# A change to a kernel

A Trainium2 kernel in raw Bass. Each change is traced through the code before it is run; then its result is given, and at the end why.

## The inputs

From the reference program:

~~~python
kernel_name = 'mk_gnn_preln_d2_gnn_r64_59b6d0'
~~~

The reference program's inputs, by name, type and shape:

~~~text
x: float32 [100000, 64]
src: int32 [50000]
dst: int32 [50000]
edge_attr_32: float32 [50000, 32]
L0_gnn_u: float32 [16, 1]
L0_gnn_W1: float32 [97, 128]
L0_gnn_b1: float32 [128]
L0_gnn_W2: float32 [128, 64]
L0_gnn_b2: float32 [64]
L1_gnn_W: float32 [64, 64]
L1_gnn_b: float32 [64]
~~~

## The kernel

This version passes the check below. Parts that the changes do not touch are left out, as marked.

~~~python
from contextlib import ExitStack
import concourse.bass as bass
from concourse import mybir
F32 = mybir.dt.float32
I32 = mybir.dt.int32
U32 = mybir.dt.uint32
BF16 = mybir.dt.bfloat16
F16 = mybir.dt.float16
ALU = mybir.AluOpType
ACT = mybir.ActivationFunctionType
AX = mybir.AxisListType
P = 128
N = 100000
E = 50000
FE = 32
D = 64
HID = 128
EPS = 1e-5
COLS = 512
POS = P * COLS
BT = 4
BLK = BT * P
BLOCKS = -(-E // BLK)
PAIRS = BLOCKS // 2
STEP = 1024
UNIT = 128
PER = 8
WP = 112
CONST = (125, 122)
# ... lines 30 to 35 stand in the diff
PAD = GROUPS * UNIT
DUMMY = STEP
ROWS = BLOCKS * STEP + DUMMY
# ... lines 39 to 44 left out
XRING = 8
HRING = 2
RRING = 4
# ... lines 48 to 64 stand in the diff
        def ps(name, shape):
            return ctx.enter_context(nc.psum_tensor(name, shape, F32))
        def sem(name):
            return ctx.enter_context(nc.semaphore(name))
        def several(name, k):
            return [sem(f"{name}_{b_}") for b_ in range(k)]
        def two(name):
            return several(name, 2)
        ident = sb("ident", [P, P])
        one = sb("one", [P, P])
        one_b = sb("one_b", [P, P], BF16)
        pos_i = sb("pos_i", [P, COLS], I32)
        pos_f = sb("pos_f", [P, COLS])
        next_pos = sb("next_pos", [P, COLS])
        low_i = sb("low_i", [P, COLS], I32)
        dummy_f = sb("dummy_f", [P, COLS])
        prow_i = sb("prow_i", [P, P], I32)
        flip = sb("flip", [P, 7, P])
        psign_i = sb("psign_i", [P, 1], I32)
# ... lines 84 to 92 stand in the diff
        limit_i = sb("limit_i", [1, GROUPS], I32)
        limit = sb("limit", [1, GROUPS])
        pad_rec = sb("pad_rec", [P, DUMMY // P * D])
# ... lines 96 to 102 left out
        b_bc = sb("b_bc", [P, D])
# ... lines 104 to 109 left out
        mask = [sb(f"mask{s}", [P, 1]) for s in range(2)]
# ... lines 111 to 128 left out
        side_out = sb("side_out", [P, 2])
        side_in = sb("side_in", [P, 2])
        row_f = sb("row_f", [1, P])
# ... lines 132 to 139 stand in the diff
        gi = [sb(f"gi{s}", [P, COLS], I32) for s in range(2)]
        share = sb("share", [P, COLS])
        sx = sb("sx", [P, COLS], I32)
        rn = [sb(f"rn{s}", [P, COLS]) for s in range(2)]
        low_node_i = sb("low_node_i", [P, 2], I32)
        low_node = sb("low_node", [P, 1])
        bound = sb("bound", [P, SPAN])
        bound_u = sb("bound_u", [P, SPAN])
# ... lines 148 to 154 stand in the diff
        start_row = [sb(f"start_row{s}", [1, GROUPS], I32) for s in range(2)]
        start_f = sb("start_f", [1, GROUPS])
        wrong = sb("wrong", [P, 6])
        wrong1 = sb("wrong1", [P, 1])
        fast = sb("fast", [1, 1], I32)
        xa = [sb(f"xa{b_}", [P, BT, D]) for b_ in range(XRING)]
        source_i = sb("source_i", [P, BT], I32)
        stage_i = sb("stage_i", [P, BT], I32)
        c_rows = [sb(f"c_rows{b_}", [96, 2 * BLK]) for b_ in range(2)]
# ... lines 164 to 174 stand in the diff
        mv = [sb(f"mv{b_}", [P, BT, 2]) for b_ in range(2)]
        sd = [sb(f"sd{b_}", [P, BT]) for b_ in range(2)]
        rstd = [sb(f"rstd{b_}", [P, BT]) for b_ in range(2)]
        nmr = [sb(f"nmr{b_}", [P, BT]) for b_ in range(2)]
        hn = [sb(f"hn{b_}", [P, BT, D]) for b_ in range(2)]
        agg = [sb(f"agg{b_}", [P, 2 * P]) for b_ in range(2)]
        whole = sb("whole", [P, BT, D])
        part = sb("part", [P, BT, D])
        gagg = sb("gagg", [D + 1, BLK])
        p_g = [ps(f"p_g{b_}", [P, BLK]) for b_ in range(2)]
        p_z = [ps(f"p_z{b_}", [P, BLK]) for b_ in range(2)]
        p_m = [ps(f"p_m{b_}", [P, BLK]) for b_ in range(2)]
# ... lines 187 to 193 left out
        s_pool = sem("pool_step")
# ... lines 195 to 207 left out
        s_base = sem("starts_summed")
# ... lines 209 to 212 left out
        s_tail = sem("tail_filled")
# ... lines 214 to 222 left out
        s_wts = sem("weights_ready")
        pool_blocks = sem("pool_blocks")
        pe_blocks = sem("pe_blocks")
# ... lines 226 to 237 stand in the diff
        d_in = [two(f"dense_in{s}") for s in range(2)]
        d_out = [several(f"dense_out{s}", ORING) for s in range(2)]
        stat_ok, var_ok, sd_ok, rstd_ok = sem("stat_ok"), sem("var_ok"), sem("sd_ok"), sem("rstd_ok")
# ... lines 241 to 264 left out
        def win_count(k):
            return sum(16 * PER // (2 if j < BLOCKS else 1) for j in range(k % WRING, k + 1, WRING))
        def delta(k):
            side, n = divmod(k, BLOCKS)
            return p_d[side][n % len(p_d[side])][:, 0:BT * D].rearrange("p (t d) -> p t d", d=D)
        high_half = [t[:, :, :].rearrange("p t d -> p (t d)").bitcast(BF16).rearrange("p (t d w) -> p t d w", t=BT, w=2)[:, :, :, 1] for t in rest]
        rec_words, win_words = [words(t) for t in rec], [words(t) for t in win]
        def rows_of(table, side, k):
            at = table[STEP * 2 * k:STEP * (2 * k + 2), :]
            if side == 0:
                return at.rearrange("(b p t) d -> p b (t d)", b=2, p=P)
            return at.rearrange("(s p) d -> p s d", p=P)
        def looped_rows(table, m):
            return table[bass.ds(STEP * m, STEP), :].rearrange("(q p t) d -> p q (t d)", p=P, t=2)
        def buf_rows(tile, b_=0):
            return tile[:, b_, :].rearrange("p (q r) -> p q r", q=4)
        def pair_rows(tile, side):
            if side == 0:
# ... lines 283 to 289 stand in the diff
            sp.wait_ge(s_pad, 1)
            full = HALF_E // COLS
            for h in range(2):
# ... lines 293 to 296 left out
            for to, of in ((0, 0), (1, 2), (2, 1)):
                sp.dma_start(w1_s[FE * to:FE * (to + 1), :], W1[FE * of:FE * (of + 1), :]).then_inc(s_w, 16)
# ... lines 299 to 305 left out
            sp.dma_start(b_bc[:, :], b.partition_broadcast(P)).then_inc(s_w, 16)
# ... lines 307 to 309 left out
            for t, a in ((dn_i, dst), (ds_i, src)):
                sp.dma_start(t[0:full, :], as_rows(a[0:full * COLS])).then_inc(s_dstl, 16)
                sp.dma_start(t[full:full + 1, 0:E - full * COLS], as_row(a[full * COLS:E])).then_inc(s_dstl, 16)
            sp.dma_start(pair[0:full - 1, :], as_rows(dst[COLS - 1:COLS - 1 + (full - 1) * COLS])[:, 0:2]).then_inc(s_dstl, 16)
# ... lines 314 to 320 stand in the diff
                sp.wait_ge(s_row, nth)
                sp.dma_start(as_rows(rows_src[r]), tile[:, :]).then_inc(s_rw, 16)
            store_row(0, tm, 1)
# ... lines 324 to 326 left out
            def windows(side, m):
                g = BLOCKS * side + m
                starts = start_row[side][0:1, PER * m:PER * (m + 1) if side == 0 else PER * m + PER // 2]
                _, at = nc.values_load_multi_w_load_instructions(starts, engines=[mybir.EngineType.SP], min_val=0, max_val=E,
                                                                 skip_runtime_bounds_check_because="each start is a count of rows, lowered to its limit on the chip")
                for n in range(AHEAD + 1) if m == 0 else [min(m + AHEAD, BLOCKS - 1)]:
                    stored = BLOCKS * side + n
                    sp.wait_ge(rec_out[stored % RRING], 16 * (stored // RRING + 1))
                if g >= WRING:
                    sp.wait_ge(expanded, g - WRING + 1)
                for q in range(PER // 2):
                    if side == 0:
# ... lines 339 to 345 stand in the diff
                if side == 0 and k == PAIRS - 1:
                    sp.dma_start(din[k % 2][:, 0, :], x[STEP * 2 * k:STEP * (2 * k + 1), :].rearrange("(p t) d -> p (t d)", p=P)).then_inc(d_in[side][k % 2], 16)
                    sp.dma_start(din[k % 2][0:(N - STEP * (2 * k + 1)) // 8, 1, :], x[STEP * (2 * k + 1):N, :].rearrange("(p t) d -> p (t d)", t=8)).then_inc(d_in[side][k % 2], 16)
# ... lines 349 to 353 left out
            for k in range(2):
                for r in range(3):
                    sp.dma_start(c_rows[k][FE * r:FE * (r + 1), :],
                                 rows_src[r, 2 * BLK * k:2 * BLK * (k + 1)].partition_broadcast(FE)).then_inc(rows_in[k], 16)
            for n in range(BLOCKS + SRC_PUT + 2):
                if n == SRC_WIN:
                    sp.wait_ge(s_preset, WRING)
                    sp.wait_ge(s_tail, 64)
                    sp.wait_ge(s_start, 1)
                if (n - SRC_HOT) % 2 == 0 and valid(n - SRC_HOT):
                    load_dense(0, (n - SRC_HOT) // 2, x)
                if valid(n - SRC_WIN):
                    windows(0, n - SRC_WIN)
                if (n - SRC_PUT) % 2 == 0 and valid(n - SRC_PUT):
                    store_dense(0, (n - SRC_PUT) // 2, T)
            for b_ in range(ORING):
                sp.wait_ge(d_out[0][b_], 16 * ((PAIRS - 1 - b_) // ORING + 1))
# ... lines 371 to 376 stand in the diff
                    if (n - DST_HOT) % 2 == 0 and valid(n - DST_HOT):
                        load_dense(1, (n - DST_HOT) // 2, T)
                    if (n - DST_PUT) % 2 == 0 and valid(n - DST_PUT):
                        store_dense(1, (n - DST_PUT) // 2, out)
                for b_ in range(ORING):
                    sp.wait_ge(d_out[1][b_], 16 * ((PAIRS - 1 - b_) // ORING + 1))
            with sp.Else():
                def dense(side, table, to):
                    def step(n):
# ... lines 386 to 392 left out
                        sp.dma_start(looped_rows(to, n), buf_rows(dout[0])).then_inc(g_dense_out[side], 16)
# ... lines 394 to 398 left out
                def load_records(side):
                    with nc.sync.Fori(0, BLOCKS) as n:
                        if side == 0:
                            sp.dma_start(rec[0][:, :, :].rearrange("p t r -> p (t r)"),
                                         recs[side][bass.ds(BLK * n, BLK), :].rearrange("(p t) r -> p (t r)", t=BT)).then_inc(g_row_in[side], 16)
                        else:
                            sp.dma_start(rec[0][:, :, 0:D], recs[side][bass.ds(BLK * n, BLK), 0:D].rearrange("(p t) d -> p t d", t=BT)).then_inc(g_row_in[side], 16)
                        sp.wait_ge(g_sent[side], 16 * BT * (n + 1))
                        sp.sem_inc(sp_steps, 1)
                for slot in range(RRING):
                    sp.wait_ge(rec_out[slot], 16 * ((BLOCKS - 1 - slot) // RRING + 1))
# ... lines 410 to 422 left out
                with nc.sync.Fori(0, BLOCKS) as n:
                    sp.dma_start(c_rows[0][0:D, 0:BLK], rows_dst[0, bass.ds(BLK * n, BLK)].partition_broadcast(D)).then_inc(g_c, 16)
                    sp.wait_ge(g_rec, n + 1)
                    sp.dma_start(recs[1][bass.ds(BLK * n, BLK), 0:D].rearrange("(p t) d -> p t d", t=BT), whole[:, :, :]).then_inc(g_stored, 16)
# ... lines 427 to 430 left out
        def _(pool):
            g = nc.gpsimd
            step = [0]
            def link(ins):
                step[0] += 1
                ins.then_inc(s_pool, 1)
                pool.wait_ge(s_pool, step[0])
            link(g.iota(pos_i[:, :], [[1, COLS]], base=0, channel_multiplier=COLS))
            link(g.iota(psign_i[:, :], [[1, 1]], base=0, channel_multiplier=1))
            link(g.iota(prow_i[:, :], [[1, P]], base=0, channel_multiplier=0))
            for m in range(7):
                g.iota(flip[:, m, :].bitcast(I32), [[2 ** (6 - m), P]], base=64, channel_multiplier=0).then_inc(s_flip, 1)
            pool.wait_ge(s_flip, 7)
            link(g.memset(dn_i[:, :], PAD))
            g.memset(ds_i[:, :], 0).then_inc(s_dpad, 1)
            pool.wait_ge(s_dpad, 1)
# ... lines 447 to 452 stand in the diff
            link(g.tensor_copy(limit[:, :], limit_i[:, :]))
            link(g.iota(base_i[:, :], [[1, GROUPS]], base=0, channel_multiplier=0))
            link(g.tensor_copy(group_of[:, :], base_i[:, :]))
            link(g.tensor_scalar(span_f[:, :], prow_i[:, 0:SPAN], 0.5, None, ALU.add))
# ... lines 457 to 460 left out
            link(g.memset(pad_rec[:, :], -1.0))
            link(g.memset(gagg[D:D + 1, :], 1.0))
            link(g.memset(wd[:, :, :], 0.0))
            for t in rec:
                link(g.memset(t[:, :, :], 0.0))
            link(g.memset(ident[:, :], 0.0))
            link(g.memset(less[:, 0:1], 0.0))
            g.affine_select(out=ident[:, :], in_=ident[:, :], compare_op=ALU.not_equal, fill=1.0, base=0,
                                 pattern=[[-1, P]], channel_multiplier=1).then_inc(s_const, 1)
# ... lines 470 to 475 left out
            g.tensor_copy(ds_f[:, :], ds_i[:, :]).then_inc(s_dplane, 1)
            pool.wait_ge(s_dplane, 1)
            pool.wait_ge(s_bound, 1)
            for k in range(SPAN):
                link(g.tensor_scalar(above[:, k, :], group_of[:, :], bound_u[:, k:k + 1], None, ALU.is_gt))
            pool.wait_ge(s_signs, SPAN)
            link(g.tensor_scalar(less[:, 1:SPAN + 1], signs[:, :], 0.5, COLS / 2, ALU.mult, ALU.add))
            g.tensor_tensor(in_group[:, :], less[:, 1:SPAN + 1], less[:, 0:SPAN], ALU.subtract).then_inc(s_above, 1)
            pool.wait_ge(s_near, 1)
            link(g.tensor_tensor(over2[:, :], limit[:, :], start_f[:, :], ALU.subtract))
            link(g.tensor_scalar(over[:, :], over2[:, :], 0.0, None, ALU.max))
            link(g.tensor_tensor(over[:, :], limit[:, :], over[:, :], ALU.subtract))
            link(g.tensor_copy(start_row[1][:, :], over[:, :]))
            link(g.tensor_scalar(over2[:, :], over2[:, :], 0.0, None, ALU.is_lt))
            link(g.tensor_tensor(over[:, 0:LAST], start_f[:, 1:LAST + 1], start_f[:, 0:LAST], ALU.subtract))
# ... lines 491 to 501 stand in the diff
                pool.wait_ge(s_preset, r + 1)
            def gather_attr(n):
                if n >= XRING:
                    pool.wait_ge(turned, n - XRING + 1)
                for t in range(BT):
                    g.indirect_dma_start(
                        out=xa[n % XRING][:, t, 0:FE], out_offset=None, in_=edge_attr,
                        in_offset=bass.IndirectOffsetOnAxis(ap=gi[0][:, BT * n + t:BT * n + t + 1], axis=0)).then_inc(gathered[n % XRING], 16)
            def gather_x(n):
                k = BLOCKS + n
                if n < XRING:
                    pool.wait_ge(turned, k - XRING + 1)
                else:
                    pool.wait_ge(h_ok, n - XRING + 1)
                for t in range(BT):
                    g.indirect_dma_start(
                        out=xa[k % XRING][:, t, :], out_offset=None, in_=T,
                        in_offset=bass.IndirectOffsetOnAxis(ap=gi[1][:, BT * n + t:BT * n + t + 1], axis=0)).then_inc(gathered[k % XRING], 16)
# ... lines 520 to 525 stand in the diff
                pool.wait_ge(table_ok, 1)
                for n in range(BLOCKS):
                    gather_x(n)
            with pool.Else():
                def scatter(side, table):
                    with g.Fori(0, BLOCKS) as n:
                        pool.wait_ge(g_row_ok[side], n + 1)
                        pool.sem_inc(pool_blocks, 1)
                        for t in range(BT):
                            g.indirect_dma_start(
                                out=table, out_offset=bass.IndirectOffsetOnAxis(ap=stage_i[:, t:t + 1], axis=0),
# ... lines 537 to 539 left out
                with g.Fori(0, BLOCKS) as n:
                    pool.wait_ge(g_edge, n + 1)
                    pool.sem_inc(pool_blocks, 1)
                    for t in range(BT):
                        g.indirect_dma_start(
                            out=source_i[:, t:t + 1], out_offset=None, in_=src.rearrange("(e a) -> e a", a=1),
                            in_offset=bass.IndirectOffsetOnAxis(ap=stage_i[:, t:t + 1], axis=0)).then_inc(g_source, 16)
                    pool.wait_ge(g_source, 16 * BT * (n + 1))
                    pool.sem_inc(pool_blocks, 1)
                    for t in range(BT):
                        g.indirect_dma_start(
                            out=xa[0][:, t, :], out_offset=None, in_=T,
                            in_offset=bass.IndirectOffsetOnAxis(ap=source_i[:, t:t + 1], axis=0)).then_inc(g_x, 16)
                scatter(1, out)
        @block.scalar
        def _(act):
# ... lines 556 to 572 left out
            act.wait_ge(s_base, 1)
# ... lines 574 to 577 left out
            def scale_attr(n):
                act.wait_ge(gathered[n % XRING], 16 * BT * (n // XRING + 1))
                for t in range(BT):
                    last = s.activation(xa[n % XRING][:, t, FE:2 * FE], xa[n % XRING][:, t, 0:FE], ACT.Copy,
                                        scale=share[:, BT * n + t:BT * n + t + 1])
                last.then_inc(scaled, 1)
            def upper_windows(m):
                g = BLOCKS + m
                starts = start_row[1][0:1, PER * m + PER // 2:PER * (m + 1)]
                _, at = nc.values_load_multi_w_load_instructions(starts, engines=[mybir.EngineType.Activation], min_val=0, max_val=E,
                                                                 skip_runtime_bounds_check_because="each start is a count of rows, lowered to its limit on the chip")
                for n in range(AHEAD + 1) if m == 0 else [min(m + AHEAD, BLOCKS - 1)]:
                    stored = BLOCKS + n
# ... lines 591 to 597 stand in the diff
                    s.dma_start(c_rows[k % 2][FE * r:FE * (r + 1), :],
                                rows_src[r, 2 * BLK * k:2 * BLK * (k + 1)].partition_broadcast(FE)).then_inc(rows_in[k % 2], 16)
            def hidden(n):
                act.wait_ge(z_ok, n + 1)
                if n >= 2:
                    act.wait_ge(m_ok, n - 1)
                s.activation(hid[n % 2][:, :].rearrange("p (t n) -> p n t", n=P), p_z[n % 2][:, :].rearrange("p (n t) -> p n t", t=BT),
                             ACT.Relu, bias=bias_z[:, :]).then_inc(hid_ok, 1)
            def upper(k):
                act.wait_ge(m_ok, k + 1)
                if k >= RRING:
                    act.wait_ge(rec_out[k % RRING], 16 * (k // RRING))
                s.copy(rec_words[k % RRING][:, :, 0:D], delta(k)).then_inc(upper_ok, 1)
            def middle(side, n):
                k = BLOCKS * side + n
# ... lines 613 to 623 stand in the diff
            from_columns(gi[0], p_t).then_inc(s_gi, 1)
            act.wait_ge(s_bound, 2)
            count_below(nodef)
# ... lines 627 to 631 left out
            from_columns(rn[0], p_g[1])
# ... lines 633 to 635 left out
            for n in range(BLOCKS + SRC_REC):
                if valid(n - 1):
                    hidden(n - 1)
                if n % 2 == 0 and n >= 2 and valid(n + 2):
                    load_rows((n + 2) // 2)
                if valid(n + 2):
                    scale_attr(n + 2)
                if n == 3:
                    act.wait_ge(s_base, 2)
                    for h, row in enumerate(p_s[0]):
                        last = s.copy(start_f[:, 400 * h:400 * (h + 1)], row[0:1, 0:400])
                    last.then_inc(s_near, 1)
                if valid(n - SRC_REC):
                    middle(0, n - SRC_REC)
# ... lines 650 to 656 stand in the diff
            def normalize(n):
                k = BLOCKS + n
                act.wait_ge(norm_ok, n + 1)
                if n >= 2:
                    act.wait_ge(ht_ok, n - 1)
                for t in range(BT):
                    last = s.activation(hn[n % 2][:, t, :], xa[k % XRING][:, t, :], ACT.Relu,
                                        bias=nmr[n % 2][:, t:t + 1], scale=rstd[n % 2][:, t:t + 1])
                last.then_inc(h_ok, 1)
            def take_turned(n):
                act.wait_ge(ht_ok, n + 1)
                if n >= 2:
                    act.wait_ge(m_ok, BLOCKS + n - 1)
                s.copy(agg[n % 2][:, :], p_g[n % 2][:, 0:2 * P]).then_inc(hts_ok, 1)
            act.wait_ge(s_fast, 1)
            with act.If(act.value_load(fast[0:1, 0:1], min_val=0, max_val=1)):
                for n in range(BLOCKS + DST_WIN):
                    if valid(n - 1):
                        normalize(n - 1)
                    if valid(n):
# ... lines 677 to 688 stand in the diff
                with s.Fori(0, BLOCKS) as n:
                    act.wait_ge(g_var, n + 1)
                    s.activation(sd[0][:, :], mv[0][:, :, 1], ACT.Sqrt, bias=eps_t[:, :]).then_inc(g_sd, 1)
# ... lines 692 to 697 left out
        def _(dve):
            step = [0]
            v = nc.vector
            def link(ins):
                step[0] += 1
                ins.then_inc(s_v, 1)
                dve.wait_ge(s_v, step[0])
# ... lines 705 to 715 left out
            def row_of_empty():
                dve.wait_ge(s_w, 192)
                link(v.scalar_tensor_tensor(bias_z[:, :], w1u[:, :], u_s[:, 0:1], b1_s[:, :], ALU.mult, ALU.add))
                v.tensor_scalar(r0[:, :], bias_z[:, :].to_broadcast([P, P]), 0.0, None, ALU.max).then_inc(s_r0, 1)
# ... lines 720 to 752 left out
            def bounds(first_node_i):
# ... lines 754 to 756 left out
                v.tensor_scalar(bound[:, :], bound_u[:, :], float(UNIT), UNIT / 2 - 0.5, ALU.mult, ALU.add).then_inc(s_bound, 1)
            def rows_above():
                for k in range(SPAN):
                    v.tensor_scalar(above[:, k, :], group_of[:, :], bound_u[:, k:k + 1], None, ALU.is_gt)
                dve.wait_ge(s_signs, SPAN * 2)
                link(v.tensor_scalar(less[:, 1:SPAN + 1], signs[:, :], 0.5, COLS / 2, ALU.mult, ALU.add))
                v.tensor_tensor(in_group[:, :], less[:, 1:SPAN + 1], less[:, 0:SPAN], ALU.subtract).then_inc(s_above, 1)
# ... lines 764 to 820 left out
            def sort(to_turn, turned_by, beside=lambda t: None):
# ... lines 822 to 839 left out
                def exchange_halves(d, of=None, half_of=None, last=False, turned_next=False):
# ... lines 841 to 848 left out
                    first, _ = pairs(first_b, d)
                    apart, _ = pairs(apart_b, d)
                    v.tensor_tensor(first, lo, hi, ALU.is_ge)
                    step[0] += 1
                    v.tensor_tensor(apart, hlo, hhi, ALU.subtract).then_inc(s_v, 1)
# ... lines 854 to 893 left out
            def decode(side):
                link(v.tensor_scalar(srcs_i[:, :], sorted_in[:, :].bitcast(I32), 2 ** LOW - 1, None, ALU.bitwise_and))
                link(v.scalar_tensor_tensor(gidx_f[:, :], half_a[:, :], float(HALF_E), srcs_i[:, :], ALU.mult, ALU.add))
                v.tensor_scalar(gidx_f[:, :], gidx_f[:, :], float(E - 1), None, ALU.min).then_inc(s_tt[side], 1)
# ... lines 898 to 907 left out
            def prepare(side, ka, kb):
# ... lines 909 to 911 left out
                v.tensor_tensor(tm[:, 0:1], nodef[:, 0:1], side_in[:, 0:1], ALU.is_equal).then_inc(s_row, 1)
                dve.wait_ge(s_row, 1 + 3 * side)
                if side == 0:
# ... lines 915 to 918 left out
                    v.tensor_scalar(td[:, :], td[:, :], BIG, None, ALU.mult).then_inc(s_row, 1)
# ... lines 920 to 925 left out
                if side == 0:
# ... lines 927 to 932 left out
                    v.tensor_scalar(hb[:, :], ha[:, :], -1.0, 1.0, ALU.mult, ALU.add).then_inc(s_row, 1)
# ... lines 934 to 952 left out
            def scans(n):
# ... lines 954 to 960 left out
                f, c, at = feats[n % 2], c_rows[n // 2 % 2], BLK * (n % 2)
                first = carry[:, 0:1] if n == 0 else feats[(n - 1) % 2][:, BLK - 1:BLK]
                v.tensor_tensor_scan(f[0:64, :], c[0:64, at:at + BLK], p_g[n % 2][0:64, :], first[0:64],
                                     ALU.mult, ALU.add)
                v.tensor_tensor_scan(f[64:96, :], c[64:96, at:at + BLK], p_g[n % 2][0:32, :], first[64:96],
                                     ALU.min, ALU.max).then_inc(feats_ok, 1)
            def remainder(k):
                dve.wait_ge(upper_ok, k + 1)
                if k >= 2:
                    dve.wait_ge(middle_ok, k - 1)
                v.tensor_tensor(rest[k % 2][:, :, :], delta(k), rec_words[k % RRING][:, :, 0:D], ALU.subtract).then_inc(rest_ok, 1)
# ... lines 972 to 1000 stand in the diff
                v.tensor_tensor(hot[0:WP, :, 2, :].rearrange("p q (n i) -> p q n i", i=2),
                                nodes[:, UNIT // 2:UNIT, :].unsqueeze(1).to_broadcast([WP, loads, UNIT // 2, 2]),
                                near[:, :, 1, :].unsqueeze(2).to_broadcast([WP, loads, UNIT // 2, 2]), ALU.is_equal).then_inc(hot_ok, 1)
            def add_dense(side, m):
                k, pair_, b_ = BLOCKS * side + m, m // 2, m % 2
                dve.wait_ge(expanded, k + 1)
                if b_ == 0:
# ... lines 1008 to 1010 left out
                to = p_e[side][m % len(p_e[side])]
                if side == 0:
                    ins = v.tensor_tensor(dout[pair_ % ORING][:, b_, :], to[:, :], din[pair_ % 2][:, b_, :], ALU.add)
                else:
                    ins = v.scalar_tensor_tensor(dout[pair_ % ORING][:, b_, :], to[:, :], 0.0, din[pair_ % 2][:, b_, :], ALU.max, ALU.add)
                ins.then_inc(added, 1)
            for n in range(BLOCKS + SRC_ADD):
                if valid(n):
                    scans(n)
# ... lines 1020 to 1030 stand in the diff
                    rows_above()
                if n == 3:
                    group_starts()
                    v.reduce_sum(wrong1[:, :], wrong[:, :], AX.X).then_inc(s_wrong, 1)
                if n == 5:
                    dve.wait_ge(s_wsum, 1)
                    v.tensor_scalar(fast[:, :], p_u[0:1, COLS - 1:COLS], 0.0, None, ALU.is_equal).then_inc(s_fast, 1)
# ... lines 1038 to 1040 left out
            with dve.If(dve.value_load(fast[0:1, 0:1], min_val=0, max_val=1)):
                def moments(n):
                    k = BLOCKS + n
                    dve.wait_ge(gathered[k % XRING], 16 * BT * (k // XRING + 1))
                    for t in range(BT):
                        last = v.bn_stats(stat[n % 2][:, t, :], xa[k % XRING][:, t, :])
# ... lines 1047 to 1051 left out
                def norm(n):
# ... lines 1053 to 1056 left out
                    dve.wait_ge(rstd_ok, n + 1)
                    v.scalar_tensor_tensor(nmr[n % 2][:, :], mv[n % 2][:, :, 0], -1.0, rstd[n % 2][:, :],
                                           ALU.mult, ALU.mult).then_inc(norm_ok, 1)
# ... lines 1060 to 1075 stand in the diff
                step[0] = links
                dve.wait_ge(s_col, 2)
                def dense(side, row):
                    def step(n, parts=1):
                        dve.wait_ge(g_dense_in[side], 16 * (n + parts))
                        v.tensor_tensor(dout[0][:, 0, :].rearrange("p (q d) -> p q d", d=D),
                                        din[0][:, 0, :].rearrange("p (q d) -> p q d", d=D),
                                        row[:, :].unsqueeze(1).to_broadcast([P, 2 * BT, D]), ALU.add).then_inc(g_dense_ok[side], 1)
# ... lines 1084 to 1088 left out
                def stage_rows(side):
                    with v.Fori(0, BLOCKS) as n:
# ... lines 1091 to 1097 left out
                        v.tensor_copy(stage_i[:, :], sx[:, bass.ds(BT * n, BT)]).then_inc(g_row_ok[side], 1)
# ... lines 1099 to 1113 left out
                with v.Fori(0, BLOCKS) as n:
                    v.tensor_copy(stage_i[:, :], gi[1][:, bass.ds(BT * n, BT)]).then_inc(g_edge, 1)
# ... lines 1116 to 1127 left out
                    v.scalar_tensor_tensor(nmr[0][:, :], mv[0][:, :, 0], -1.0, rstd[0][:, :], ALU.mult, ALU.mult).then_inc(g_norm, 1)
# ... lines 1129 to 1131 left out
                    v.tensor_tensor_scan(gagg[0:D, :], c_rows[0][0:D, 0:BLK], p_g[0][0:D, :], carry[0:D, 0:1],
                                         ALU.mult, ALU.add).then_inc(g_agg, 1)
                    dve.wait_ge(g_agg, n + 1)
                    v.tensor_copy(carry[0:D, :], gagg[0:D, BLK - 1:BLK]).then_inc(g_carry, 1)
                    dve.wait_ge(g_y, n + 1)
                    v.scalar_tensor_tensor(whole[:, :, :], p_m[0][:, 0:BT * D].rearrange("p (t d) -> p t d", d=D), 0.0,
                                           relub[:, :].unsqueeze(1).to_broadcast([P, BT, D]),
                                           ALU.max, ALU.subtract).then_inc(g_rec, 1)
# ... lines 1140 to 1145 left out
        def _(pe):
            mm = nc.tensor.matmul
# ... lines 1148 to 1157 left out
            def sum_starts(side, nth):
# ... lines 1159 to 1163 left out
                last.then_inc(s_base, 1)
# ... lines 1165 to 1175 left out
            def between_turns(t):
                if t == 7:
                    sum_starts(1, 1)
                elif t == 5:
                    pe.wait_ge(s_r0, 1)
                    mm(p_g[0][:, 0:D], r0[:, :], w2_s[:, :], start=True, stop=True)
                    tr(p_g[1][:, 0:D], w_s[:, :], ident[0:D, 0:D]).then_inc(s_pw, 1)
            def index_turns(side):
# ... lines 1184 to 1187 left out
                mm(p_u[:, 259:260], shifted[:, 2:P + 2], side_out[:, 1:2], start=True, stop=True).then_inc(s_pt[side], 1)
# ... lines 1189 to 1191 left out
            tr(p_u[0:1, 0:P], rowmax[:, :], ident[:, :]).then_inc(s_pt[0], 1)
            pe.wait_ge(s_tt[0], 18)
            mm(p_u[:, 256:257], pmax[0:1, 0:P], one[0:1, 0:1], start=True, stop=True).then_inc(s_pt[0], 1)
# ... lines 1195 to 1212 left out
            def layer1(n):
# ... lines 1214 to 1217 left out
                mm(p_z[n % 2][:, :], w1_s[:, :], feats[n % 2][:, :], start=True, stop=True).then_inc(z_ok, 1)
            def layer2(n):
                pe.wait_ge(hid_ok, n + 1)
                if n >= 2:
                    pe.wait_ge(rest_ok, n - 1)
                mm(p_m[n % 2][:, 0:BT * D], one_b[0:3, :], nc3[0:3, :, :].rearrange("p q d -> p (q d)"), start=True, stop=False)
                for t in range(BT):
                    last = mm(p_m[n % 2][:, D * t:D * (t + 1)], hid[n % 2][:, P * t:P * (t + 1)], w2_s[:, :], start=False, stop=t == BT - 1)
                last.then_inc(m_ok, 1)
            def expand(side, m):
                k = BLOCKS * side + m
                ring = p_e[side]
                to = ring[m % len(ring)]
                if side == 1 or m >= 2:
                    pe.wait_ge(added, max(k - len(ring) + 1, BLOCKS * side))
                    if side == 0:
                        keep_busy(to)
# ... lines 1235 to 1250 stand in the diff
            turn_attr(0)
            for n in range(BLOCKS + SRC_EXP):
                if valid(n + 1):
# ... lines 1254 to 1256 left out
                if n == 5:
                    pe.wait_ge(s_wrong, 1)
                    mm(p_u[0:1, COLS - 1:COLS], wrong1[:, 0:1], one[:, 0:1], start=True, stop=True).then_inc(s_wsum, 1)
                if valid(n - SRC_EXP):
                    expand(0, n - SRC_EXP)
                if valid(n - 1):
                    layer2(n - 1)
                if valid(n):
                    layer1(n)
            pe.wait_ge(s_fast, 1)
            with pe.If(pe.value_load(fast[0:1, 0:1], min_val=0, max_val=1)):
                def turn_h(n):
# ... lines 1269 to 1271 left out
                    for h in range(2):
                        last = tr(p_g[n % 2][:, P * h:P * (h + 1)], hn[n % 2][:, 2 * h:2 * h + 2, :].rearrange("p t d -> p (t d)"), ident[:, :])
                    last.then_inc(ht_ok, 1)
# ... lines 1275 to 1281 stand in the diff
                    last.then_inc(m_ok, 1)
                for n in range(BLOCKS + DST_EXP):
                    if valid(n - DST_EXP):
                        expand(1, n - DST_EXP)
                    if valid(n - DST_CONV):
                        conv(n - DST_CONV)
                    if valid(n - 1):
# ... lines 1289 to 1322 left out
~~~

## The check

Each version is built for the chip and then run in the instruction-level simulator with its race detector on. The run must end, and the outputs must be finite and agree with the reference within bounds. A version can fail by a data race, a semaphore race, a deadlock, NaN or inf, wrong values, a read of memory that it has not written, or a refusal by the build. The simulator fills memory that was never written with NaN and refuses most reads of bytes that still belong to an earlier tile.

## Change 1, to the kernel above

~~~diff
--- before.py
+++ after.py
@@ -30,6 +30,8 @@
 AHEAD = 2
 REC = 98
 KEY = 96
+REC1 = 66
+KEY1 = 64
 GROUPS = 800
 SPAN = 12
 LAST = BLOCKS * PER
@@ -48,17 +50,18 @@
 WRING = 4
 ORING = 3
 SRC_REC, SRC_WIN, SRC_HOT, SRC_EXP, SRC_ADD, SRC_PUT = 2, 5, 7, 8, 9, 11
-DST_TAKE, DST_CONV, DST_UP, DST_REC, DST_WIN, DST_HOT, DST_EXP, DST_ADD, DST_PUT = 2, 3, 4, 5, 9, 11, 12, 13, 15
+DST_TAKE, DST_CONV, DST_REC, DST_WIN, DST_HOT, DST_EXP, DST_ADD, DST_PUT = 2, 3, 4, 8, 10, 11, 12, 14
 assert BLOCKS % 2 == 0 and N <= BLOCKS * STEP and PAD % STEP == 0
 assert HALF_E < 2 ** LOW and LOW_TOP < 255 * 256 and PAD + HIGH_ADD < 2 ** 17
 assert BT * REC <= DUMMY // P * D
+assert HRING * STEP + WRING * PER * REC1 <= SPAN * GROUPS // 2
 def valid(n):
     return 0 <= n < BLOCKS
 def build(nc, x, src, dst, edge_attr, u, W1, b1, W2, b2, W, b, out):
     T = nc.dram_tensor("node_table", [ROWS, D], F32).ap()
     rows_src = nc.dram_tensor("rows_src", [3, POS], F32).ap()
     rows_dst = nc.dram_tensor("rows_dst", [1, POS], F32).ap()
-    recs = [nc.dram_tensor(f"records{s}", [(BLOCKS + 1) * BLK, REC], F32).ap() for s in range(2)]
+    recs = [nc.dram_tensor(f"records{s}", [(BLOCKS + 1) * BLK, width], F32).ap() for s, width in enumerate((REC, REC1))]
     with ExitStack() as ctx:
         def sb(name, shape, dt=F32):
             return ctx.enter_context(nc.sbuf_tensor(name, shape, dt))
@@ -84,9 +87,10 @@
         psign = sb("psign", [P, 1])
         eps_t = sb("eps_t", [P, 1])
         shifted = sb("shifted", [P, P + 2])
-        node_i16 = sb("node_i16", [P, 2 * UNIT], I32)
         node_of = sb("node_of", [P, 2 * UNIT], BF16)
         base_i = sb("base_i", [P, GROUPS], I32)
+        node_i16 = base_i[:, 0:2 * UNIT]
+        block_node = sb("block_node", [P, STEP])
         base_f = sb("base_f", [P, GROUPS])
         group_of = sb("group_of", [P, GROUPS], F16)
         span_f = sb("span_f", [P, SPAN])
@@ -132,8 +136,6 @@
         rowmax = sb("rowmax", [P, 1])
         pmax = sb("pmax", [1, P + 1])
         carry_p = sb("carry_p", [P, 1])
-        dn_i = sb("dn_i", [P, COLS], I32)
-        ds_i = sb("ds_i", [P, COLS], I32)
         dn_f = sb("dn_f", [P, COLS])
         ds_f = sb("ds_f", [P, COLS])
         pair = sb("pair", [P, 2], I32)
@@ -148,7 +150,9 @@
         signs = sb("signs", [P, SPAN])
         less = sb("less", [P, SPAN + 1])
         in_group = sb("in_group", [P, SPAN], F16)
-        above = sb("above", [P, SPAN, GROUPS], F16)
+        shared = sb("shared", [P, SPAN * GROUPS], F16)
+        above = shared[:, :].rearrange("p (k g) -> p k g", g=GROUPS)
+        shared_f = shared[:, :].bitcast(F32)
         sign_out = sb("sign_out", [P, COLS])
         over = sb("over", [1, GROUPS])
         over2 = sb("over2", [1, GROUPS])
@@ -164,11 +168,15 @@
         feats = [sb(f"feats{b_}", [96, BLK]) for b_ in range(2)]
         carry = sb("carry", [96, 1])
         hid = [sb(f"hid{b_}", [P, BLK]) for b_ in range(2)]
+        dn_i, ds_i = hid[0][:, :].bitcast(I32), hid[1][:, :].bitcast(I32)
         rec = [sb(f"rec{b_}", [P, BT, REC]) for b_ in range(RRING)]
         win = [sb(f"win{b_}", [P, 8, REC]) for b_ in range(WRING)]
         rest = [sb(f"rest{b_}", [P, BT, D]) for b_ in range(2)]
         rel = [sb(f"rel{b_}", [P, 8, 2], BF16) for b_ in range(2)]
-        oneh = [[sb(f"oneh{s}_{b_}", [P, *shape, UNIT], BF16) for b_ in range(HRING)] for s, shape in enumerate(((PER // 2, 3), (PER,)))]
+        oneh = [sb(f"oneh{b_}", [P, PER // 2, 3, UNIT], BF16) for b_ in range(HRING)]
+        hot1 = [shared_f[:, STEP * b_:STEP * (b_ + 1)].rearrange("p (s n) -> p s n", n=UNIT) for b_ in range(HRING)]
+        win1 = [shared_f[:, HRING * STEP + PER * REC1 * b_:HRING * STEP + PER * REC1 * (b_ + 1)].rearrange("p (s r) -> p s r", r=REC1) for b_ in range(WRING)]
+        rec1 = [t[:, :, :].rearrange("p t r -> p (t r)")[:, 0:BT * REC1].rearrange("p (t r) -> p t r", r=REC1) for t in rec]
         din = [sb(f"din{b_}", [P, 2, BLK]) for b_ in range(2)]
         dout = [sb(f"dout{b_}", [P, 2, BLK]) for b_ in range(ORING)]
         stat = [sb(f"stat{b_}", [P, BT, 6]) for b_ in range(2)]
@@ -226,12 +234,14 @@
         sp_steps = sem("sp_steps")
         s_r0 = sem("r0_ready")
         s_preset = sem("windows_preset")
+        s_preset1 = sem("dst_windows_preset")
         s_start = sem("src_starts_ready")
         gathered = several("gathered", XRING)
         rows_in = two("rows_in")
         scaled, turned, scanned, feats_ok = sem("scaled"), sem("turned"), sem("scanned"), sem("feats_ok")
         z_ok, hid_ok, m_ok = sem("z_ok"), sem("hid_ok"), sem("m_ok")
         upper_ok, rest_ok, middle_ok, lower_ok = sem("upper_ok"), sem("rest_ok"), sem("middle_ok"), sem("lower_ok")
+        copied = sem("convolved_copied")
         rec_out = several("rec_out", RRING)
         win_in = several("win_in", WRING)
         rel_ok, hot_ok, expanded, added = sem("rel_ok"), sem("hot_ok"), sem("expanded"), sem("added")
@@ -283,7 +293,7 @@
                 return tile[:, :, :]
             return tile[:, :, :].rearrange("p b (s d) -> p (b s) d", d=D)
         left = N - (BLOCKS - 1) * STEP - 512
-        def rec_rows(side, n, width=REC):
+        def rec_rows(side, n):
             return recs[side][BLK * n:BLK * (n + 1), :].rearrange("(p t) r -> p (t r)", t=BT)
         @block.sync
         def _(sp):
@@ -314,7 +324,7 @@
             sp.dma_start(pair[full - 1:full, :], as_row(dst[full * COLS - 1:full * COLS + 1])).then_inc(s_dstl, 16)
             sp.wait_ge(s_const, 1)
             for s in range(2):
-                sp.dma_start(recs[s][BLOCKS * BLK:, :].rearrange("(p t) r -> p (t r)", t=BT), pad_rec[:, 0:BT * REC]).then_inc(s_tail, 16)
+                sp.dma_start(recs[s][BLOCKS * BLK:, :].rearrange("(p t) r -> p (t r)", t=BT), pad_rec[:, 0:BT * (REC, REC1)[s]]).then_inc(s_tail, 16)
             for t in (T, out):
                 sp.dma_start(t[BLOCKS * STEP:ROWS, :].rearrange("(p c) d -> p (c d)", p=P), pad_rec[:, :]).then_inc(s_tail, 16)
             def store_row(r, tile, nth):
@@ -339,7 +349,7 @@
                         sp.dma_start(win[g % WRING][0:WP, 2 * q:2 * q + 2, :],
                                      recs[side][bass.ds(at[2 * q], 2 * WP), :].rearrange("(a p) r -> p a r", a=2)).then_inc(win_in[g % WRING], 16)
                     else:
-                        sp.dma_start(win[g % WRING][0:WP, q, :], recs[side][bass.ds(at[q], WP), :]).then_inc(win_in[g % WRING], 16)
+                        sp.dma_start(win1[g % WRING][0:WP, q, :], recs[side][bass.ds(at[q], WP), :]).then_inc(win_in[g % WRING], 16)
             def load_dense(side, k, table):
                 if k >= 2 or side == 1:
                     sp.wait_ge(added, BLOCKS * side + max(2 * k - 2, 0))
@@ -371,6 +381,7 @@
             sp.sem_inc(table_ok, 1)
             sp.wait_ge(s_fast, 1)
             with sp.If(sp.value_load(fast[0:1, 0:1], min_val=0, max_val=1)):
+                sp.wait_ge(s_preset1, WRING)
                 for n in range(BLOCKS + DST_PUT + 2):
                     if valid(n - DST_WIN):
                         windows(1, n - DST_WIN)
@@ -447,6 +458,8 @@
             pool.wait_ge(s_keys, 1)
             link(g.iota(node_i16[:, :], [[1, 2 * UNIT]], base=0, channel_multiplier=0))
             link(g.tensor_copy(node_of[:, :], node_i16[:, :]))
+            link(g.iota(block_node[:, :].bitcast(I32), [[1, STEP]], base=0, channel_multiplier=0))
+            link(g.tensor_copy(block_node[:, :], block_node[:, :].bitcast(I32)))
             link(g.iota(base_i[:, :], [[UNIT, GROUPS]], base=0, channel_multiplier=0))
             link(g.tensor_copy(base_f[:, :], base_i[:, :]))
             link(g.iota(limit_i[:, :], [[BLK, GROUPS // PER], [0, PER]], base=(AHEAD + 1) * BLK - 2 * WP, channel_multiplier=0))
@@ -491,11 +504,9 @@
             link(g.tensor_scalar(over[:, 0:LAST], over[:, 0:LAST], float(WP), None, ALU.is_gt))
             g.tensor_tensor(over[:, 0:LAST], over[:, 0:LAST], over2[:, 0:LAST], ALU.add).then_inc(s_rows1, 1)
             pool.wait_ge(s_wts, 1)
-            for t in oneh[0]:
+            for t in oneh:
                 link(g.memset(t[96:P, :, :, :], 0.0))
                 link(g.tensor_copy(t[96:P, :, 0:2, :], mask[0][96:P, 0:1].unsqueeze(2).unsqueeze(3).to_broadcast([P - 96, PER // 2, 2, UNIT])))
-            for t in oneh[1]:
-                link(g.tensor_copy(t[96:P, :, :], mask[1][96:P, 0:1].unsqueeze(2).to_broadcast([P - 96, PER, UNIT])))
             for r, (t, w) in enumerate(zip(win, win_words)):
                 link(g.memset(t[96:P, :, :], 0.0))
                 g.tensor_copy(w[96:P, :, 0:D], c3[1][96:P, :].unsqueeze(1).to_broadcast([P - 96, 8, D])).then_inc(s_preset, 1)
@@ -520,6 +531,16 @@
             pool.wait_ge(s_gi, 1)
             for n in range(BLOCKS):
                 gather_attr(n)
+            for b_ in range(XRING):
+                pool.wait_ge(gathered[b_], 16 * BT * len(range(b_, BLOCKS, XRING)))
+            pool.wait_ge(s_base, 2)
+            for t in hot1:
+                link(g.tensor_copy(t[96:P, :, :], ident[96:P, P - 1:P].unsqueeze(2).to_broadcast([P - 96, PER, UNIT])))
+            for r, t in enumerate(win1):
+                link(g.memset(t[96:P, :, :], 0.0))
+                g.tensor_tensor(t[96:P, :, 0:D], b_bc[96:P, :].unsqueeze(1).to_broadcast([P - 96, PER, D]),
+                                ident[96:P, P - 1:P].unsqueeze(2).to_broadcast([P - 96, PER, D]), ALU.mult).then_inc(s_preset1, 1)
+                pool.wait_ge(s_preset1, r + 1)
             pool.wait_ge(s_fast, 1)
             with pool.If(pool.value_load(fast[0:1, 0:1], min_val=0, max_val=1)):
                 pool.wait_ge(s_dcols, 1)
@@ -591,7 +612,7 @@
                     act.wait_ge(rec_out[stored % RRING], 16 * (stored // RRING + 1))
                 act.wait_ge(expanded, g - WRING + 1)
                 for q in range(PER // 2):
-                    s.dma_start(win[g % WRING][0:WP, PER // 2 + q, :], recs[1][bass.ds(at[q], WP), :]).then_inc(win_in[g % WRING], 16)
+                    s.dma_start(win1[g % WRING][0:WP, PER // 2 + q, :], recs[1][bass.ds(at[q], WP), :]).then_inc(win_in[g % WRING], 16)
             def load_rows(k):
                 act.wait_ge(feats_ok, 2 * k - 2)
                 for r in range(3):
@@ -613,11 +634,20 @@
                 act.wait_ge(rest_ok, k + 1)
                 s.copy(rec[k % RRING][:, :, KEY], rn[side][:, BT * n:BT * (n + 1)])
                 s.copy(rec_words[k % RRING][:, :, D:2 * D], high_half[k % 2]).then_inc(middle_ok, 1)
-            def store_rec(side, n):
-                k = BLOCKS * side + n
-                act.wait_ge(middle_ok, k + 1)
-                act.wait_ge(lower_ok, k + 1)
-                s.dma_start(rec_rows(side, n), rec[k % RRING][:, :, :].rearrange("p t r -> p (t r)")).then_inc(rec_out[k % RRING], 16)
+            def store_rec(n):
+                act.wait_ge(middle_ok, n + 1)
+                act.wait_ge(lower_ok, n + 1)
+                s.dma_start(rec_rows(0, n), rec[n % RRING][:, :, :].rearrange("p t r -> p (t r)")).then_inc(rec_out[n % RRING], 16)
+            def convolved_record(n):
+                k = BLOCKS + n
+                act.wait_ge(m_ok, k + 1)
+                act.wait_ge(rec_out[k % RRING], 16 * (k // RRING))
+                s.copy(rec1[k % RRING][:, :, KEY1], rn[1][:, BT * n:BT * (n + 1)])
+                s.copy(rec1[k % RRING][:, :, 0:D], delta(k)).then_inc(copied, 1)
+            def store_convolved(n):
+                k = BLOCKS + n
+                act.wait_ge(copied, n + 1)
+                s.dma_start(rec_rows(1, n), rec1[k % RRING].rearrange("p t r -> p (t r)")).then_inc(rec_out[k % RRING], 16)
             def from_columns(to, of):
                 return s.copy(to[:, :].rearrange("c (n t) -> c t n", t=BT), of[:, :].rearrange("c (t n) -> c t n", n=P))
             act.wait_ge(s_pt[0], 15)
@@ -650,7 +680,7 @@
                 if valid(n - 1):
                     upper(n - 1)
                 if valid(n - SRC_REC):
-                    store_rec(0, n - SRC_REC)
+                    store_rec(n - SRC_REC)
             def deviation(n):
                 act.wait_ge(var_ok, n + 1)
                 s.activation(sd[n % 2][:, :], mv[n % 2][:, :, 1], ACT.Sqrt, bias=eps_t[:, :]).then_inc(sd_ok, 1)
@@ -677,12 +707,10 @@
                         deviation(n)
                     if valid(n - DST_TAKE):
                         take_turned(n - DST_TAKE)
-                    if valid(n - DST_UP):
-                        upper(BLOCKS + n - DST_UP)
                     if valid(n - DST_REC):
-                        middle(1, n - DST_REC)
+                        convolved_record(n - DST_REC)
                     if valid(n - DST_REC):
-                        store_rec(1, n - DST_REC)
+                        store_convolved(n - DST_REC)
                     if valid(n - DST_WIN):
                         upper_windows(n - DST_WIN)
             with act.Else():
@@ -972,29 +1000,30 @@
             def lower(k):
                 dve.wait_ge(rest_ok, k + 1)
                 v.tensor_tensor(rec_words[k % RRING][:, :, 2 * D:3 * D], rest[k % 2][:, :, :], high_half[k % 2], ALU.subtract).then_inc(lower_ok, 1)
-            def relative(side, m):
-                k = BLOCKS * side + m
+            def relative(m):
+                k = m
                 dve.wait_ge(win_in[k % WRING], win_count(k))
-                if side == 1:
-                    v.tensor_tensor(rel[k % 2][0:WP, :, :], win[k % WRING][0:WP, :, KEY].unsqueeze(2).to_broadcast([WP, PER, 2]),
-                                    base_f[0:WP, PER * m:PER * (m + 1)].unsqueeze(2).to_broadcast([WP, PER, 2]), ALU.subtract).then_inc(rel_ok, 1)
-                    return
                 v.tensor_tensor(rel[k % 2][0:WP, :, :].rearrange("p (q a) i -> p q a i", a=2),
                                 win[k % WRING][0:WP, :, KEY].rearrange("p (q a) -> p q a", a=2).unsqueeze(3).to_broadcast([WP, PER // 2, 2, 2]),
                                 base_f[0:WP, PER * m:PER * (m + 1):2].unsqueeze(2).unsqueeze(3).to_broadcast([WP, PER // 2, 2, 2]),
                                 ALU.subtract).then_inc(rel_ok, 1)
-            def onehots(side, m):
-                k = BLOCKS * side + m
+            def onehots1(m):
+                k = BLOCKS + m
+                if m >= HRING:
+                    dve.wait_ge(expanded, k - HRING + 1)
+                else:
+                    dve.wait_ge(s_preset1, WRING)
+                dve.wait_ge(win_in[k % WRING], win_count(k))
+                v.scalar_tensor_tensor(hot1[m % HRING][0:WP, :, :], block_node[0:WP, :].rearrange("p (s n) -> p s n", n=UNIT), float(STEP * m),
+                                       win1[k % WRING][0:WP, :, KEY1].unsqueeze(2).to_broadcast([WP, PER, UNIT]),
+                                       ALU.add, ALU.is_equal).then_inc(hot_ok, 1)
+            def onehots(m):
+                k = m
                 if m >= HRING:
                     dve.wait_ge(expanded, k - HRING + 1)
                 dve.wait_ge(rel_ok, k + 1)
-                hot, near = oneh[side][m % HRING], rel[k % 2][0:WP, :, :].rearrange("p (q a) i -> p q a i", a=2)
+                hot, near = oneh[m % HRING], rel[k % 2][0:WP, :, :].rearrange("p (q a) i -> p q a i", a=2)
                 nodes, loads = node_of[0:WP, :].rearrange("p (n i) -> p n i", i=2), PER // 2
-                if side == 1:
-                    v.tensor_tensor(hot[0:WP, :, :].rearrange("p s (n i) -> p s n i", i=2),
-                                    nodes[:, 0:UNIT // 2, :].unsqueeze(1).to_broadcast([WP, PER, UNIT // 2, 2]),
-                                    rel[k % 2][0:WP, :, :].unsqueeze(2).to_broadcast([WP, PER, UNIT // 2, 2]), ALU.is_equal).then_inc(hot_ok, 1)
-                    return
                 v.tensor_tensor(hot[0:WP, :, 0:2, :].rearrange("p q s (n i) -> p q (s n) i", i=2),
                                 nodes.unsqueeze(1).to_broadcast([WP, loads, UNIT, 2]),
                                 near[:, :, 0, :].unsqueeze(2).to_broadcast([WP, loads, UNIT, 2]), ALU.is_equal)
@@ -1020,11 +1049,11 @@
                 if valid(n - SRC_ADD):
                     add_dense(0, n - SRC_ADD)
                 if valid(n - SRC_HOT):
-                    relative(0, n - SRC_HOT)
+                    relative(n - SRC_HOT)
                 if valid(n - SRC_REC):
                     remainder(n - SRC_REC)
                 if valid(n - SRC_HOT):
-                    onehots(0, n - SRC_HOT)
+                    onehots(n - SRC_HOT)
                 if valid(n - SRC_REC):
                     lower(n - SRC_REC)
                 if n == 1:
@@ -1060,16 +1089,10 @@
                 for n in range(BLOCKS + DST_ADD):
                     if valid(n):
                         moments(n)
-                    if valid(n - DST_HOT):
-                        relative(1, n - DST_HOT)
-                    if valid(n - DST_REC):
-                        remainder(BLOCKS + n - DST_REC)
                     if valid(n):
                         norm(n)
-                    if valid(n - DST_REC):
-                        lower(BLOCKS + n - DST_REC)
                     if valid(n - DST_HOT):
-                        onehots(1, n - DST_HOT)
+                        onehots1(n - DST_HOT)
                     if valid(n - DST_ADD):
                         add_dense(1, n - DST_ADD)
             with dve.Else():
@@ -1235,16 +1258,14 @@
                 pe.wait_ge(hot_ok, k + 1)
                 if side == 1:
                     for s in range(PER):
-                        for w in range(3):
-                            last = mm(to[:, D * s:D * (s + 1)], oneh[1][m % HRING][:, s, :], win_words[k % WRING][:, s, D * w:D * (w + 1)],
-                                      start=w == 0, stop=w == 2)
+                        last = mm(to[:, D * s:D * (s + 1)], hot1[m % HRING][:, s, :], win1[k % WRING][:, s, 0:D], start=True, stop=True)
                     last.then_inc(expanded, 1)
                     return
                 for q in range(PER // 2):
                     for t, parts in enumerate((((0, 0),), ((1, 0), (2, 1)))):
                         for j, (s, a) in enumerate(parts):
                             for w in range(3):
-                                last = mm(to[:, (2 * q + t) * D:(2 * q + t + 1) * D], oneh[side][m % HRING][:, q, s, :],
+                                last = mm(to[:, (2 * q + t) * D:(2 * q + t + 1) * D], oneh[m % HRING][:, q, s, :],
                                           win_words[k % WRING][:, 2 * q + a, D * w:D * (w + 1)],
                                           start=j == 0 and w == 0, stop=j == len(parts) - 1 and w == 2)
                 last.then_inc(expanded, 1)
@@ -1275,7 +1296,10 @@
                 def conv(n):
                     k = BLOCKS + n
                     pe.wait_ge(hts_ok, n + 1)
-                    pe.wait_ge(rest_ok, max(k - 2, BLOCKS))
+                    if n < 3:
+                        pe.wait_ge(rest_ok, BLOCKS)
+                    else:
+                        pe.wait_ge(copied, n - 2)
                     for h in range(2):
                         last = mm(p_d[1][n % 3][:, P * h:P * (h + 1)], agg[n % 2][:, P * h:P * (h + 1)], wd[:, :, :].rearrange("p t d -> p (t d)"),
                                   start=True, stop=True)
~~~

### Trace

Step 1. Hunks in order.
- Constants: REC1 = 66, KEY1 = 64, the DST offsets shift, and a space assert is added.
- `recs[1]` narrows to 66 columns.
- `node_i16` becomes a view of `base_i`, and `block_node` is new.
- `dn_i`, `ds_i` become views of `hid[0]`, `hid[1]`.
- `above` becomes a view of `shared`. `hot1` and `win1` are fp32 views of the same bytes, and `rec1` views `rec`.
- Semaphores `s_preset1` and `copied` are new.
- SP: the tail width changes, windows go into `win1`, and a wait on `s_preset1` is added.
- Pool: fills `block_node`, waits for the attribute gathers and `s_base`, then presets `hot1` and `win1`.
- Activation: `convolved_record` and `store_convolved` replace upper/middle/store for side 1.
- Vector: `onehots1` replaces relative, remainder, lower and onehots for side 1.
- PE: one fp32 matmul per group, and `conv` waits on `copied`.

Step 2. Space and extents. Removed: `node_i16` 1024 B, `dn_i` and `ds_i` 4096 B, `oneh[1]` 2×8×128×2 = 4096 B. Added: `block_node` 4096 B. The total shrinks. `shared` holds 12×800 fp16 = 4800 fp32. `hot1` takes 0..2047 and `win1` takes 2048 + 4×8×66 = 4160. Nothing overlaps inside the view and nothing exceeds it.

Step 3. `node_i16` over `base_i`. The iota, the copy to `node_of`, and the later iota into `base_i` are each inside `link`, which waits on `s_pool` after each one. The `block_node` int-to-float conversion is in place with equal element sizes and offsets, and is also linked. Values reach 1023, so they are exact.

Step 4. `dn_i`/`ds_i` over `hid`. The int planes are filled by pool and the SP loads. The visible reader is `g.tensor_copy(ds_f[:, :], ds_i[:, :])` with `s_dplane`. The first write to `hid` is `hidden(0)`, after z_ok ≥ 1, which follows layer1(0), `feats_ok`, `scans(0)` and the sorted edges. Pool's copy comes before its `s_above` increment and the gathers that feed scans. The reader of `dn_i` is in left-out lines; it likely lies before the same chain. Sizes agree: 512 words.

Step 5. Do presets overwrite `above` while PE still reads it? `sum_starts` ends with `last.then_inc(s_base, 1)`, once per side. `pool.wait_ge(s_base, 2)` stands before the first `hot1` write. Matmuls complete in order, so both sums have read `above`, and the Vector writes of `above` precede the second sum. That closes it for pool. Can the gathered waits hang? BLOCKS = 98; slot 0 gets n = 0, 8, ..., 96, which is 13 gathers, and `len(range(0, 98, 8))` = 13. Slot 2 has 12. Every `gather_attr` was issued earlier, and none needs a later pool action.

Step 6. Preset contents. `ident[96:P, P-1:P]` is 1 on partition 127 only. So `hot1` row 127 is 1 and rows 112..126 are 0. `win1` row 127 is b, and rows 112..126 are 0 after the linked memset. Rows 96..111 are rewritten by windows and by the comparison, since WP = 112. The contraction therefore adds b once per node. `b_bc` is loaded under `s_w`. Pool reads it after `s_wts`, whose producer is left out; the bias words in `c3[1]` that pool also reads need the same load.

Step 7. Who orders the window writes after the presets on rows 96..111? SP has `sp.wait_ge(s_preset1, WRING)`. Activation's `upper_windows` has no such wait. At m = 0 it waits for `rec_out` of k = 98, 99, 100. Those stores wait `copied`, then m_ok, hts_ok, ht_ok, h_ok and norm_ok; `moments` waits `gathered` from `gather_x`, which pool issues only after `pool.wait_ge(s_preset1, r + 1)` for r = 3. For k = 98, slot 2 needs 16·4·(12+1), which cannot be met by the 12 attribute gathers alone. So Activation's DMA is ordered after the presets. `onehots1` waits `s_preset1` for m = 0, 1, and later trips follow in program order.

Step 8. Record ring. k = 98 uses slot 2 and waits 16·24; side 0 stores 2, 6, ..., 94 number 24. k = 100 uses slot 0 and waits 16·25; 0, 4, ..., 96 number 25. k = 195 uses slot 3 and waits 16·48, which is the store of 191. Before each store, `copied` ≥ n+1 covers both copies on the in-order Activation engine. Column 65 of each row is not rewritten. It holds old initialised bits, and neither `0:D` nor KEY1 reads it. The pad rows hold -1.0 in all 66 columns. Is `rn[1]` ready for the key copy? Its producer is left out. Pool's `s_dcols` wait precedes `gather_x`, which lies upstream of m_ok.

Step 9. PSUM of `conv`. n = 0, 1, 2 wait rest_ok ≥ 98, reached by remainder(97), exactly what max(k-2, 98) gave. n = 3 waits copied ≥ 1, so delta of n = 0 has been read before bank 0 of the three is rewritten. n = 97 waits 95, which is the copy of n = 94. No remaining wait needs rest_ok, middle_ok or lower_ok above 98: `upper`, `middle`, `remainder` and `lower` are no longer called for side 1.

Step 10. Windows and rings. Each side 1 block posts 4 DMAs from SP and 4 from Activation, 128 in all, matching `win_count`'s 16·8. Refilling slot g%4 waits expanded ≥ g-3, so expand(g-4) is finished, and its comparison before it. `hot1[m%2]` waits expanded ≥ k-1, meaning expand(m-2). Window start at most 50000 plus 112 rows stays inside 99·512 = 50688.

Step 11. Deadlock with the new offsets. Block m: record at Activation trip m+4, windows at m+8, comparison at m+10, expand at m+11, add at m+12. Windows(m) need record m+2 (trip m+6) and expand(m-4) (PE trip m+7). The comparison needs expand(m-2), PE trip m+9. Expand needs adds of earlier blocks. PE trip m+9 runs conv(m+6), needing copied for m+3, Activation trip m+7. SP's dense load of pair k at trip 2k+10 needs add(2k-3) at Vector trip 2k+9. All point backward. At m = 95..97 the `min(m + AHEAD, BLOCKS - 1)` wait names record 97, stored at trip 101.

Step 12. Arithmetic and legality. `scalar_tensor_tensor` computes block_node + 1024m == key. With m = 97 the largest is 100351, exact in fp32. Index s·128+n is node 128(8m+s)+n, the old relative match. Both tensor inputs start at partition 0. The matmul takes two fp32 operands, K = 128, M = 128, N = 64, and eight groups of 64 fill one bank. Each has start and stop and accumulates nothing, so clearing the bank's bits does no harm. Partitions 112..127 are initialised, so no NaN enters through a zero weight.

Step 13. Slow branch. It writes `recs[1]` columns 0:D, and `looped_rows` is untouched. Left-out lines such as `keep_busy` could name a reshaped buffer, which the print does not show.

Step 14. Nothing found fails. The riskiest new access is Activation's window DMA into `win1` rows 96..111 without its own preset wait. It is closed by pool's `pool.wait_ge(s_preset1, r + 1)` before `gather_x`, through the records. The forecast is a pass, with residual doubt over the left-out readers of `dn_i`.

Verdict before the run: it passes the check (chance of passing: 84 in 100).

### Result

The version passed the check. It also gave the right result on a Trainium2 chip.

## Why change 1 passed

A near version failed with a data race:

~~~text
RaceCondition: Serialization hazard (Pool instruction with Q7 core 6 reading SBUF partitions 96-111 then Pool instruction with Q7 core 0 reading SBUF partitions 96-111): the earlier instruction completes at semaphore $141 >= 832 and engine Pool has only waited for $141 >= 768 when the current instruction issues; two Q7 cores both reading, or both writing, the same 16 SBUF partitions at the same time can corrupt data and hang the Pool engine (seen on trn2 hardware). Make the Pool engine wait for the earlier instruction's completion before it issues the current one.
Earlier instruction:
[cut]
~~~

From that version to this one:

~~~diff
--- before.py
+++ after.py
@@ -532,4 +532,6 @@
             for n in range(BLOCKS):
                 gather_attr(n)
+            for b_ in range(XRING):
+                pool.wait_ge(gathered[b_], 16 * BT * len(range(b_, BLOCKS, XRING)))
             pool.wait_ge(s_base, 2)
             for t in hot1:
~~~

The new presets are Pool compute instructions that start at partition 96. In `link(g.tensor_copy(t[96:P, :, :], ident[96:P, P - 1:P]...` Q7 core 0 therefore handles partitions 96 to 111. The preceding `gather_attr` calls issue indirect DMAs whose offsets `gi[0][:, ...]` start at partition 0, so core 6 reads the same 16 partitions there. Two cores must not read them at once. That rule comes from the message, which calls the hazard seen on trn2 hardware.

The near version lacked the loop `pool.wait_ge(gathered[b_], 16 * BT * len(range(b_, BLOCKS, XRING)))`. Its earlier instruction completes at 832 = 64·13, the full count of a slot with thirteen blocks, and Pool had only 768 = 64·12. The last attribute gather waits for `turned` to reach 90. That covers blocks 0 to 89, hence twelve in slot 0 and twelve in slot 1, likely the source of 768. The pair is likely a gather of block 96 or 97 and the first `hot1` preset. `pool.wait_ge(s_base, 2)` covers PE's reads of `above`, not that gather.

The added loop waits for the full count on all eight slots. Every gather has then completed before the start-96 presets issue. The chip result was right as well.

The trace in hindsight. The forecast was right, but the trace never reached the hazard that the near version shows. Step 5 recounted the `gathered` waits, thirteen in slot 0 and twelve in slot 2, and asked only whether they could hang. It did not ask what they prevent, and step 14 ranked the `win1` DMA as the riskiest access. Steps 4, 6, 8 and 13 rested partly on left-out lines: the reader of `dn_i`, the producer of `s_wts`, the producer of `rn[1]`, and the body of `keep_busy`. The pass and the chip result leave no visible failure from these for the tested inputs. The slow branch is not shown to have run.

To carry over. When Pool compute that reads operands starting at partition 96 is placed after indirect DMAs whose offsets start at partition 0, check that a wait of Pool covers the completion of every gather, or an explicit drain of Pool does, because different Q7 cores read the same 16 partitions.
